# A change to a kernel

A Trainium2 kernel in raw Bass. Each change is traced through the code before it is run; then its result is given, and at the end why.

## The inputs

From the reference program:

~~~python
kernel_name = 'mk_adaln_ffn_d2_seqx_r8_c5d1bc'
~~~

The reference program's inputs, by name, type and shape:

~~~text
x: float32 [64, 32, 512]
cond_128: float32 [64, 128]
fside_S_0: float32 [32]
L0_cond_W0: float32 [128, 128]
L0_cond_b0: float32 [128]
L0_cond_W1: float32 [128, 128]
L0_cond_b1: float32 [128]
L0_cond_W2: float32 [128, 8]
L0_cond_b2: float32 [8]
L0_cond_weight: float32 [8, 32, 32, 1]
L0_cond_bias_k: float32 [8, 32]
L0_ffn_gate_w: float32 [8, 512]
L0_ffn_base_w: float32 [512, 512]
L0_ffn_base_b: float32 [512]
L0_ffn_lora_A: float32 [8, 16, 512]
L0_ffn_lora_B: float32 [8, 512, 16]
L1_cond_weight: float32 [32, 8, 9]
L1_cond_c_weight: float32 [32, 128]
L1_ffn_router_w: float32 [4, 512]
L1_ffn_A: float32 [4, 16, 512]
L1_ffn_B: float32 [4, 512, 16]
~~~

## The kernel

This version passes the check below. Parts that the changes do not touch are left out, as marked.

~~~python
from contextlib import ExitStack
import concourse.bass as bass
from concourse import mybir
F32 = mybir.dt.float32
F32R = mybir.dt.float32r
ALU = mybir.AluOpType
ACT = mybir.ActivationFunctionType
AX_X = mybir.AxisListType.X
def two_layer_mixer(nc: bass.Bass, x, cond, fside, W0, b0, W1, b1, W2, b2, mix_w, mix_b,
                    gate_w, base_w, base_b, lora_A, lora_B, conv_w, ctx_w, router_w, A1, B1, out):
    P = 128
    NB, C, D = x.shape
    TT = NB * C // P
    BT = P // C
    TG = 4
    G = TT // TG
    DC = D // P
    CD = cond.shape[1]
    K0 = W2.shape[1]
    E0, R, _ = lora_A.shape
    ER0 = E0 * R
    LG = ER0 + E0
    E1 = router_w.shape[0]
    ER1 = E1 * R
    PJ = ER1 + E1
    CI, TAPS = conv_w.shape[1:]
    PAD = TAPS // 2
    TA = 5
    TB = TAPS - TA
# ... lines 30 to 34 left out
    with ExitStack() as ctx:
        def sb(name, shape, dt=F32):
            return ctx.enter_context(nc.sbuf_tensor(name, shape, dt))
        def sem(name):
            return ctx.enter_context(nc.semaphore(name))
        ident = sb("ident", [P, P])
# ... lines 41 to 54 left out
        mixw_s = x1[0:K0, 0:C * C // D, :].rearrange("k t d -> k (t d)")
# ... lines 56 to 77 left out
        att3 = sb("att3", [NB, 3, 32])
        att3T = sb("att3T", [P, NB], F32R)
        attT = sb("attT", [K0, NB])
        mixT = sb("mixT", [P, TT, P])
# ... lines 82 to 86 left out
        pj_sum = sb("pj_sum", [P, PJ])
# ... lines 88 to 112 left out
        mixw3 = zh[:, :, :, :].rearrange("p t k e -> p (t k e)")[:, 0:C * C]
# ... lines 114 to 117 left out
        def gate_tiles(n, e):
            return dict(top=sb(f"top{n}", [P, TG]), above=sb(f"above{n}", [P, TG, e, 2, e]),
                        eq=sb(f"eq{n}", [P, TG, e, e]), rank=sb(f"rank{n}", [P, TG, e]),
                        dif=sb(f"dif{n}", [P, TG, e]), ex=sb(f"ex{n}", [P, TG, e]),
                        kept=sb(f"kept{n}", [P, TG, e]), tot=sb(f"tot{n}", [P, TG]),
                        inv=sb(f"inv{n}", [P, TG]), w=sb(f"w{n}", [P, TG, e]))
        gate0 = gate_tiles(0, E0)
        gate1 = gate_tiles(1, E1)
        ps = ctx.enter_context(nc.psum_tensor("ps", [P, 8, 512], F32))
        TP0, TP1, ZA, ZB, PR, Y = 0, 1, 2, 3, 4, 5
        MISC = 3
# ... lines 129 to 131 left out
        in_cond, in_w0, in_b0, in_w1, in_b1, in_w2, in_b2, in_mixw, in_mixb = (
            sem(f"in_{n}") for n in ("cond", "w0", "b0", "w1", "b1", "w2", "b2", "mixw", "mixb"))
# ... lines 134 to 139 left out
        att_max, att_exp, att_inv, att_ok, att3_zero, attT_mm, att3_hi, att3_ok, attT_ok = (
            sem(n) for n in ("att_max", "att_exp", "att_inv", "att_ok", "att3_zero", "attT_mm",
                             "att3_hi", "att3_ok", "attT_ok"))
        mixw3_zero, mixw3_hi, mixw3_ok, warm_ok, lgT_mm, lg_ok = (
            sem(n) for n in ("mixw3_zero", "mixw3_hi", "mixw3_ok", "warm_ok", "lgT_mm", "lg_ok"))
        mixb_mm, mixb_ok, ctx_mm, ctx_ok, mixw_mm, mixw_a, mixw_v = (
            sem(n) for n in ("mixb_mm", "mixb_ok", "ctx_mm", "ctx_ok", "mixw_mm", "mixw_a", "mixw_v"))
        sum_mm, sum_ok, mix_zero, tap_ok, pad_ok = (
            sem(n) for n in ("sum_mm", "sum_ok", "mix_zero", "tap_ok", "pad_ok"))
        inner_ok = sem("inner_ok")
        prep_mm, prep_hi, prep_ok = sem("prep_mm"), sem("prep_hi"), sem("prep_ok")
        c0_mm, c0_full, c0_hi, c0_lo, lg_mm, lg_out = (
            sem(n) for n in ("c0_mm", "c0_full", "c0_hi", "c0_lo", "lg_mm", "lg_out"))
# ... lines 153 to 162 left out
        def lg_unit(c0):
            moves = []
            for n, c in enumerate((c0, c0 + 1)):
                moves.append((n * LG, la_s[:, c * P:(c + 1) * P]))
                moves.append((n * LG + ER0, gw_s[:, c * P:(c + 1) * P]))
            return dict(need=[(in_lg, 32)], moves=moves, n=2 * LG,
                        full=lgT[:, c0:c0 + 2, :].rearrange("p c e -> p (c e)"))
        def base_unit(c):
            return dict(need=[(in_base, 16)], n=D, hi=base_h[:, c, :], lo=base_l[:, c, :],
                        moves=[(o * P, base_s[:, o, c * P:(c + 1) * P]) for o in range(DC)])
        def ctxw_unit():
            return dict(need=[(in_ctx, 16)], moves=[(0, ctxw_s[:, :])], full=ctxwT[:, :], n=P)
        def lb_unit():
            return dict(need=[(inner_ok, 1)], n=D, hi=lb_h[:, :], lo=lb_l[:, :], spread=DC,
                        moves=[(o * P, lb_s[:, o, :, :].rearrange("p e r -> p (e r)")) for o in range(DC)])
        def pj_unit(c, k0, k1):
            return dict(need=[(in_a1, 32), (pad_ok, 1)], n=(k1 - k0) * PJ,
                        hi=pj_h[:, c, k0:k1, :].rearrange("p k e -> p (k e)"),
                        lo=pj_l[:, c, k0:k1, :].rearrange("p k e -> p (k e)"),
                        moves=[((k - k0) * PJ, a1_s[:, c * P + 2 * PAD - k:c * P + 2 * PAD - k + P])
                               for k in range(k0, k1)])
        def tap_unit(k0, k1):
            return dict(need=[(tap_ok, TAPS)], n=(k1 - k0) * P,
                        hi=tap_h[:, k0:k1, :].rearrange("p k e -> p (k e)"),
                        lo=tap_l[:, k0:k1, :].rearrange("p k e -> p (k e)"),
                        moves=[((k - k0) * P, tapm[:, k, :]) for k in range(k0, k1)])
        def b1e_unit():
            return dict(need=[(inner_ok, 3)], n=D, hi=b1e_h[:, :], lo=b1e_l[:, :], spread=DC,
                        moves=[(o * P, b1e_s[:, o, :, :, :].rearrange("p a e r -> p (a e r)"))
                               for o in range(DC)])
        lg_units = [lg_unit(0), lg_unit(2)]
        for u, bank in zip(lg_units, (TP0, ZA)):
            u["bank"], u["src"] = bank, ps[:, bank, 0:u["n"]]
        units = [base_unit(c) for c in range(DC)] + [ctxw_unit(), lb_unit()]
        units += [pj_unit(c, *k) for c in range(DC) for k in ((0, TA), (TA, TAPS))]
        units += [tap_unit(k, k + 3) for k in range(0, TAPS, 3)] + [b1e_unit()]
        N1 = len(units)
        PREP_BANKS = (TP1, ZA, Y, Y + 1, Y + 2)
        for n, u in enumerate(units):
            u["bank"] = PREP_BANKS[n % len(PREP_BANKS)]
            before = [m for m in range(n) if units[m]["bank"] == u["bank"]]
            u["after"] = before[-1] + 1 if before else 0
            u["his"] = sum("hi" in v for v in units[:n + 1])
            u["src"] = ps[:, u["bank"], 0:u["n"]]
            if "spread" in u:
                u["src"] = u["src"].rearrange("p (o q) -> p q o", o=u["spread"])
                u["hi"], u["lo"] = (v.rearrange("p (q o) -> p q o", o=u["spread"]) for v in (u["hi"], u["lo"]))
        NBASE, NCTX, NPJ = DC, DC + 1, DC + 2 + 2 * DC
        late = list(range(N1))
        late.insert(late.index(NPJ) + 1, "pj_sum")
        late.insert(late.index(NCTX) + 2, "ctx")
        late.insert(late.index(NBASE) + 1, "base_sum")
        shares = [late[len(late) * t // TG:len(late) * (t + 1) // TG] for t in range(TG)]
        def copy_mix_blocks(copy, quads):
            for q in quads:
                for j in range(BT):
                    src = ps[q * C:(q + 1) * C, PR, :].rearrange("p (m n) -> p m n", n=NB)[:, :, j:NB:BT]
                    last = copy(mixT[j * C:(j + 1) * C, :, j * C + q:(j + 1) * C:BT], src.rearrange("p m n -> p n m"))
            return last
        def mw_half(where, half, a):
            rows = slice(half * ER1, (half + 1) * ER1)
            if where is ps:
                return ps[rows, TP1, 0:TG // 2 * P].rearrange("p (q n) -> p q n", n=P)
            return mwT[rows, :].rearrange("p (q a n) -> p q a n", a=2, n=P)[:, :, a, :]
        block = ctx.enter_context(nc.Block())
        @block.sync
        def _(sp):
            def load_x(g, t):
                sp.dma_start(xr[:, t, :], x_h[g, t]).then_inc(x_in[t], 16)
            def refill(g):
                for t in range(TG):
                    sp.wait_ge(c0_mm, TG * (g - 1) + t + 1)
                    sp.wait_ge(xb_ok, TG * (g - 1) + t + 1)
                    load_x(g, t)
            def store(g):
                for t in range(TG):
                    sp.wait_ge(out_ok, TG * (g + 1) + t + 1)
                    sp.dma_start(out_h[g, t], outb[:, t, :]).then_inc(out_done[t], 16)
            sp.dma_start(cond_s[:, :], cond).then_inc(in_cond, 16)
            sp.dma_start(w0_s[:, :], W0).then_inc(in_w0, 16)
            sp.dma_start(b0_s[:, :], b0.rearrange("(p a) -> p a", a=1)).then_inc(in_b0, 16)
            sp.dma_start(w1_s[:, :], W1).then_inc(in_w1, 16)
            sp.dma_start(mixw_s[:, :], mix_w.rearrange("k o i a -> k (o i a)")).then_inc(in_mixw, 16)
            sp.dma_start(b1_s[:, :], b1.rearrange("(p a) -> p a", a=1)).then_inc(in_b1, 16)
            sp.dma_start(w2_s[:, :], W2).then_inc(in_w2, 16)
            sp.dma_start(b2_s[:, :], b2.rearrange("(a k) -> a k", a=1)).then_inc(in_b2, 16)
            sp.dma_start(la_s[:, :], lora_A.rearrange("e r d -> (e r) d")).then_inc(in_lg, 16)
            sp.dma_start(gw_s[:, :], gate_w).then_inc(in_lg, 16)
            load_x(0, 0)
            sp.dma_start(mixb_s[:, :, :], mix_b.unsqueeze(1).to_broadcast([K0, BT, C])).then_inc(in_mixb, 16)
            sp.dma_start(base_s[:, :, :], base_w.rearrange("(o p) d -> p o d", p=P)).then_inc(in_base, 16)
            load_x(0, 1)
            sp.dma_start(ctxw_s[:, :], ctx_w.partition_broadcast(BT)).then_inc(in_ctx, 16)
            load_x(0, 2)
            sp.dma_start(lb_in, lora_B.rearrange("e (p o) r -> p e (o r)", p=P)).then_inc(in_lb, 16)
            load_x(0, 3)
            sp.dma_start(a1_s[0:ER1, PAD:PAD + D], A1.rearrange("e r d -> (e r) d")).then_inc(in_a1, 16)
            sp.dma_start(a1_s[ER1:PJ, PAD:PAD + D], router_w).then_inc(in_a1, 16)
            sp.dma_start(conv_s[:, :, :], conv_w.partition_broadcast(BT)).then_inc(in_conv, 16)
            sp.dma_start(fside_s[:, :], fside.rearrange("(p a) -> p a", a=1).partition_broadcast(BT)).then_inc(in_fside, 16)
            sp.dma_start(b1e_in, B1.rearrange("e (p o) r -> p e (o r)", p=P)).then_inc(in_b1e, 16)
            for t in range(TG):
                sp.sem_inc(out_done[t], 16)
            refill(1)
            with nc.sync.Fori(1, G - 1) as i:
                refill(i + 1)
                store(i - 1)
            store(G - 2)
            store(G - 1)
            for t in range(TG):
                sp.wait_ge(out_done[t], 16 * (G + 1))
        @block.gpsimd
        def _(pool):
            nc.gpsimd.memset(warm[:, :], 0.0).then_inc(warm_ok, 1)
            nc.gpsimd.memset(ident[:, :], 0.0).then_inc(const_step, 1)
            pool.wait_ge(const_step, 1)
            nc.gpsimd.affine_select(out=ident[:, :], in_=ident[:, :], compare_op=ALU.not_equal, fill=1.0,
                                    base=0, pattern=[[-1, P]], channel_multiplier=1).then_inc(consts, 1)
            nc.gpsimd.memset(ones[:, :], 1.0).then_inc(consts, 1)
            nc.gpsimd.memset(mixw3.bitcast(F32), 0.0).then_inc(mixw3_zero, 1)
            nc.gpsimd.memset(att3[:, :, :], 0.0).then_inc(att3_zero, 1)
            nc.gpsimd.memset(mixT[:, :, :], 0.0).then_inc(mix_zero, 1)
            nc.gpsimd.memset(ones_r[:, :].bitcast(F32), 1.0).then_inc(consts, 1)
            nc.gpsimd.memset(lower[:, :, :], 1.0).then_inc(const_step, 1)
# ... lines 287 to 309 left out
            for n in range(2):
                nc.gpsimd.tensor_copy(b1e_s[:, :, n, :, :],
                                      b1e_in.rearrange("p e (o r) -> p o e r", r=R)).then_inc(inner_ok, 1)
            def bias_x(i, t, l1):
                pool.wait_ge(x_in[t], 16 * (i + 1))
                if l1:
                    pool.wait_ge(x1_ok, TG * (i - 1) + t + 1)
                nc.gpsimd.tensor_tensor(xb[:, t, :], xr[:, t, :], baseb_s[:, :], ALU.add).then_inc(xb_step, 1)
                pool.wait_ge(bias_ok, TG * i + t + 1)
                pool.wait_ge(xb_step, TG * i + t + 1)
                nc.gpsimd.tensor_tensor(xb[:, t, :], xb[:, t, :], xb_b[:, :], ALU.add).then_inc(xb_ok, 1)
            def context(p, after):
                if after:
                    pool.wait_ge(pj_ok, p)
                nc.gpsimd.tensor_tensor(pj_ctx[:, :, :], pj_sum[:, :].unsqueeze(1).to_broadcast([P, TG, PJ]),
                                        ctxbias[:, bass.ds(TG * p, TG)].unsqueeze(2).to_broadcast([P, TG, PJ]),
                                        ALU.mult).then_inc(pj_ctx_ok, 1)
            pool.wait_ge(in_baseb, 16)
            for t in range(TG):
                bias_x(0, t, False)
            pool.wait_ge(sum_ok, 3)
            pool.wait_ge(ctx_ok, 1)
            context(0, False)
            with nc.gpsimd.Fori(1, G) as i:
                for t in range(TG):
# ... lines 335 to 337 left out
        def _(act):
            def prep(n):
                u = units[n]
                if "hi" in u:
                    act.wait_ge(prep_mm, n + 1)
                    nc.scalar.activation(u["hi"], u["src"], ACT.Copy).then_inc(prep_hi, 1)
            act.wait_ge(warm_ok, 1)
            nc.scalar.activation(warm[:, :], warm[:, :], ACT.Gelu)
            act.wait_ge(in_b0, 16)
            act.wait_ge(h1_mm, 1)
            nc.scalar.activation(h1T[:, :], ps[:, MISC, 0:NB], ACT.Gelu, bias=b0_s[:, :]).then_inc(h1_ok, 1)
            act.wait_ge(in_b1, 16)
            act.wait_ge(h2_mm, 1)
            nc.scalar.activation(h2T[:, :], ps[:, MISC, 0:NB], ACT.Gelu, bias=b1_s[:, :]).then_inc(h2_ok, 1)
            act.wait_ge(att_max, 1)
            nc.scalar.activation(att_e[:, :], ps[0:NB, Y, 0:K0], ACT.Exp, bias=att_m[:, :],
                                 accum_out=att_s[:, :]).then_inc(att_exp, 1)
            for n, u in enumerate(lg_units):
                act.wait_ge(lgT_mm, n + 1)
                nc.scalar.activation(u["full"], u["src"], ACT.Copy).then_inc(lg_ok, 1)
            act.wait_ge(mixw_mm, 1)
            act.wait_ge(mix_zero, 1)
            copy_mix_blocks(nc.scalar.copy, (0, 1)).then_inc(mixw_a, 1)
            act.wait_ge(sum_mm, 1)
            nc.scalar.activation(lg_sum[:, :], ps[:, MISC, 0:LG], ACT.Copy).then_inc(sum_ok, 1)
            def late_step(n):
                if n == "base_sum":
                    act.wait_ge(sum_mm, 2)
                    nc.scalar.activation(base_sum[:, :], ps[:, MISC, 0:D], ACT.Copy).then_inc(sum_ok, 1)
                elif n == "pj_sum":
                    act.wait_ge(sum_mm, 3)
                    nc.scalar.activation(pj_sum[:, :], ps[:, MISC, 0:PJ], ACT.Copy).then_inc(sum_ok, 1)
                elif n != "ctx":
                    prep(n)
            def bias_term(i, t, first):
                if not first:
                    act.wait_ge(xb_ok, TG * i + t)
                nc.scalar.activation(xb_b[:, :], base_sum[:, :], ACT.Copy,
                                     scale=mixbias[:, bass.ds(TG * i + t, 1)]).then_inc(bias_ok, 1)
            def keep_x1(i, t):
                act.wait_ge(out_ok, TG * (i - 1) + t + 1)
                act.wait_ge(x1_ok, TG * (i - 1) + t + 1)
                nc.scalar.activation(x1p[:, t, :], x1[:, t, :], ACT.Copy).then_inc(x1p_ok, 1)
            def phase1(i, l0, l1, shares=None):
                p = i - 1
                for t in range(TG):
                    if l0:
                        act.wait_ge(c0_mm, TG * i + t + 1)
                        nc.scalar.activation(c0f[:, t, :], ps[:, TP0, :], ACT.Copy).then_inc(c0_full, 1)
                    for n in (shares[t] if shares else ()):
                        late_step(n)
                    if l1:
                        if t + 1 < TG:
                            act.wait_ge(x1T_mm, TG * p + t + 2)
                            nc.scalar.activation(x1Th[:, (t + 1) % 2, :], ps[:, TP1, :], ACT.Copy).then_inc(x1T_hi, 1)
                        act.wait_ge(za_mm, TG * p + t + 1)
                        nc.scalar.activation(zh[:, t, 0:TA, :].rearrange("p k e -> p (k e)"),
                                             ps[:, ZA, 0:TA * PJ], ACT.Copy).then_inc(za_hi, 1)
                        act.wait_ge(zb_mm, TG * p + t + 1)
                        nc.scalar.activation(zh[:, t, TA:TAPS, :].rearrange("p k e -> p (k e)"),
                                             ps[:, ZB, 0:TB * PJ], ACT.Copy).then_inc(zb_hi, 1)
                        keep_x1(i, t)
                        if l0:
                            bias_term(i, t, False)
                if shares:
                    act.wait_ge(mixb_ok, 1)
                    for t in range(TG):
                        bias_term(0, t, t == 0)
            def phase2(i, l0, l1):
                if l0:
                    act.wait_ge(dif0_ok, i + 1)
                    nc.scalar.activation(gate0["ex"][:, :, :], gate0["dif"][:, :, :], ACT.Exp).then_inc(ex0_ok, 1)
                if l1:
                    act.wait_ge(dif1_ok, i)
                    nc.scalar.activation(gate1["ex"][:, :, :], gate1["dif"][:, :, :], ACT.Exp).then_inc(ex1_ok, 1)
                if l0:
                    act.wait_ge(lwT_mm, i + 1)
                    nc.scalar.activation(lwTh[:, :], ps[:, TP0, :], ACT.Copy).then_inc(lwT_hi, 1)
                if l1:
                    act.wait_ge(mwT_mm, i)
                    for a in range(2):
                        nc.scalar.activation(mw_half(mwT, 0, a), mw_half(ps, a, a), ACT.Copy).then_inc(mwT_hi, 1)
                if l0:
                    act.wait_ge(x1T_mm, TG * i + 1)
                    nc.scalar.activation(x1Th[:, 0, :], ps[:, TP1, :], ACT.Copy).then_inc(x1T_hi, 1)
            phase1(0, True, False, shares)
            phase2(0, True, False)
            with nc.scalar.Fori(1, G) as i:
                phase1(i, True, True)
                phase2(i, True, True)
            phase1(G, False, True)
            phase2(G, False, True)
        @block.vector
        def _(dve):
            def prep(n):
                u = units[n]
                if "hi" in u:
                    dve.wait_ge(prep_hi, u["his"])
                    nc.vector.tensor_tensor(u["lo"], u["src"], u["hi"].bitcast(F32), ALU.subtract).then_inc(prep_ok, 1)
                else:
                    dve.wait_ge(prep_mm, n + 1)
                    nc.vector.tensor_copy(u["full"], u["src"]).then_inc(prep_ok, 1)
            dve.wait_ge(condT_mm, 1)
            nc.vector.tensor_copy(condT[:, :], ps[:, MISC, 0:NB]).then_inc(condT_ok, 1)
            dve.wait_ge(in_mixw, 16)
            dve.wait_ge(mixw3_zero, 1)
            for n in range(2):
                nc.vector.tensor_copy(mixw3[32 * n:32 * n + K0, :], mixw_s).then_inc(mixw3_hi, 1)
            dve.wait_ge(att_mm, 1)
            nc.vector.reduce_max(att_m[:, :], ps[0:NB, Y, 0:K0], AX_X, negate=True).then_inc(att_max, 1)
            dve.wait_ge(att_exp, 1)
            nc.vector.reciprocal(att_r[:, :], att_s[:, :]).then_inc(att_inv, 1)
            dve.wait_ge(att_inv, 1)
            dve.wait_ge(att3_zero, 1)
            nc.vector.tensor_scalar(att3[:, :, 0:K0], att_e[:, :].unsqueeze(1).to_broadcast([NB, 3, K0]),
                                    att_r[:, 0:1], None, ALU.mult).then_inc(att_ok, 1)
            dve.wait_ge(mixw3_hi, 1)
            nc.vector.tensor_tensor(mixw3[64:64 + K0, :], mixw_s, mixw3[0:K0, :].bitcast(F32),
                                    ALU.subtract).then_inc(mixw3_ok, 1)
            dve.wait_ge(attT_mm, 1)
            nc.vector.tensor_copy(att3T[0:64 + K0, :], ps[0:64 + K0, MISC, 0:NB]).then_inc(att3_hi, 1)
            dve.wait_ge(att3_hi, 1)
            nc.vector.tensor_tensor(att3T[32:32 + K0, :], ps[32:32 + K0, MISC, 0:NB],
                                    att3T[32:32 + K0, :].bitcast(F32), ALU.subtract).then_inc(att3_ok, 1)
            nc.vector.tensor_copy(attT[:, :], ps[0:K0, MISC, 0:NB]).then_inc(attT_ok, 1)
            dve.wait_ge(mixw_mm, 1)
            dve.wait_ge(mix_zero, 1)
            copy_mix_blocks(nc.vector.tensor_copy, (2, 3)).then_inc(mixw_v, 1)
            dve.wait_ge(mixb_mm, 1)
            for j in range(BT):
                last = nc.vector.tensor_copy(mixbias[j * C:(j + 1) * C, :], ps[j * C:(j + 1) * C, Y + 1, j:NB:BT])
            last.then_inc(mixb_ok, 1)
            dve.wait_ge(consts, 4)
            dve.wait_ge(mixb_ok, 1)
            dve.wait_ge(sum_ok, 1)
            def gates(i, g, logits, e, scale, step_sem, dif_ok, ex_ok, n0, out_w):
                count = [0]
                def step(ins):
                    count[0] += 1
                    ins.then_inc(step_sem, 1)
                    dve.wait_ge(step_sem, n0 + count[0])
# ... lines 479 to 484 left out
                nc.vector.tensor_tensor(g["dif"][:, :, :], logits,
                                        g["top"][:, :].unsqueeze(2).to_broadcast([P, TG, e]),
                                        ALU.subtract).then_inc(dif_ok, 1)
                low = lower[:, 0:e, 0:e].unsqueeze(1).to_broadcast([P, TG, e, e])
                step(nc.vector.tensor_tensor(above[:, :, :, 1, :], g["eq"][:, :, :, :], low, ALU.mult))
# ... lines 490 to 499 left out
            GATE_STEPS = 7
            def minus_hi(lo, bank, hi):
                return nc.vector.tensor_tensor(lo, bank, hi.bitcast(F32), ALU.subtract)
            def late_step(n):
                if n == "ctx":
                    dve.wait_ge(ctx_mm, 1)
                    dve.wait_ge(in_fside, 16)
                    for j in range(BT):
                        rows = slice(j * C, (j + 1) * C)
                        last = nc.vector.tensor_scalar(ctxbias[rows, :], ps[rows, MISC, j:NB:BT],
                                                       fside_s[rows, 0:1], None, ALU.add)
                    last.then_inc(ctx_ok, 1)
                elif n not in ("base_sum", "pj_sum"):
                    prep(n)
            def phase1(i, l0, l1, shares=None):
                p = i - 1
                for t in range(TG):
                    if l0:
                        dve.wait_ge(c0_full, TG * i + t + 1)
                        nc.vector.tensor_copy(c0h[:, t, :], c0f[:, t, :]).then_inc(c0_hi, 1)
                        dve.wait_ge(c0_hi, TG * i + t + 1)
                        minus_hi(c0l[:, t, :], c0f[:, t, :], c0h[:, t, :]).then_inc(c0_lo, 1)
                    for n in (shares[t] if shares else ()):
                        late_step(n)
                    if l1:
                        if t + 1 < TG:
                            dve.wait_ge(x1T_hi, TG * p + t + 2)
                            minus_hi(x1Tl[:, (t + 1) % 2, :], ps[:, TP1, :], x1Th[:, (t + 1) % 2, :]).then_inc(x1T_lo, 1)
                        dve.wait_ge(za_hi, TG * p + t + 1)
                        minus_hi(zl[:, t, 0:TA, :].rearrange("p k e -> p (k e)"), ps[:, ZA, 0:TA * PJ],
                                 zh[:, t, 0:TA, :].rearrange("p k e -> p (k e)")).then_inc(za_lo, 1)
                        dve.wait_ge(zb_hi, TG * p + t + 1)
                        minus_hi(zl[:, t, TA:TAPS, :].rearrange("p k e -> p (k e)"), ps[:, ZB, 0:TB * PJ],
                                 zh[:, t, TA:TAPS, :].rearrange("p k e -> p (k e)")).then_inc(zb_lo, 1)
                    if l0:
                        dve.wait_ge(lg_mm, TG * i + t + 1)
                        nc.vector.scalar_tensor_tensor(out=lgs[:, t, :], in0=lg_sum[:, :],
                                                       scalar=mixbias[:, bass.ds(TG * i + t, 1)],
                                                       in1=ps[:, PR, 0:LG], op0=ALU.mult, op1=ALU.add).then_inc(lg_out, 1)
            def phase2(i, l0, l1):
                p = i - 1
                if l0:
                    dve.wait_ge(lg_out, TG * (i + 1))
                    gates(i + 1, gate0, lgs[:, :, ER0:LG], E0, SCALE0, gate0_step, dif0_ok, ex0_ok,
                          GATE_STEPS * i, None)
                    nc.vector.tensor_tensor(lw[:, :, :].rearrange("p t (e r) -> p t e r", r=R),
                                            lgs[:, :, 0:ER0].rearrange("p t (e r) -> p t e r", r=R),
                                            gate0["w"][:, :, :].unsqueeze(3).to_broadcast([P, TG, E0, R]),
                                            ALU.mult).then_inc(lw_ok, 1)
                if l1:
                    dve.wait_ge(pj_mm, i)
                    dve.wait_ge(pj_ctx_ok, i)
                    nc.vector.tensor_tensor(pj[:, :, :], ps[:, PR, 0:TG * PJ].rearrange("p (t e) -> p t e", e=PJ),
                                            pj_ctx[:, :, :], ALU.add).then_inc(pj_ok, 1)
                    dve.wait_ge(pj_ok, i)
                    gates(i, gate1, pj[:, :, ER1:PJ], E1, SCALE1, gate1_step, dif1_ok, ex1_ok,
                          GATE_STEPS * p, None)
                    nc.vector.tensor_tensor(mw[:, :, :].rearrange("p t (e r) -> p t e r", r=R),
                                            pj[:, :, 0:ER1].rearrange("p t (e r) -> p t e r", r=R),
                                            gate1["w"][:, :, :].unsqueeze(3).to_broadcast([P, TG, E1, R]),
                                            ALU.mult).then_inc(mw_ok, 1)
                if l0:
                    dve.wait_ge(lwT_hi, i + 1)
                    minus_hi(lwTl[:, :], ps[:, TP0, :], lwTh[:, :]).then_inc(lwT_lo, 1)
                def make_x1(t):
                    dve.wait_ge(y_mm, TG * i + t + 1)
                    dve.wait_ge(xb_ok, TG * i + t + 1)
                    if l1:
                        dve.wait_ge(x1p_ok, TG * p + t + 1)
                    nc.vector.tensor_tensor(x1[:, t, :], ps[:, y_bank[t], :], xb[:, t, :], ALU.add).then_inc(x1_ok, 1)
                def make_out(t):
                    dve.wait_ge(d_mm, TG * p + t + 1)
                    dve.wait_ge(x1p_ok, TG * p + t + 1)
                    dve.wait_ge(out_done[t], 16 * i)
                    nc.vector.tensor_tensor(outb[:, t, :], ps[:, ZA + t % 2, :], x1p[:, t, :], ALU.add).then_inc(out_ok, 1)
                if l0:
                    for t in range(TG - 1):
                        make_x1(t)
                if l1:
                    for a in range(2):
                        dve.wait_ge(mwT_hi, 2 * p + a + 1)
                        minus_hi(mw_half(mwT, 1, a), mw_half(ps, a, a), mw_half(mwT, 0, a)).then_inc(mwT_lo, 1)
                    make_out(0)
                    make_out(1)
                if l0:
                    dve.wait_ge(x1T_hi, TG * i + 1)
                    minus_hi(x1Tl[:, 0, :], ps[:, TP1, :], x1Th[:, 0, :]).then_inc(x1T_lo, 1)
                if l0:
                    make_x1(TG - 1)
                if l1:
                    make_out(2)
                    make_out(3)
            dve.sem_inc(out_ok, TG)
            phase1(0, True, False, shares)
            phase2(0, True, False)
            with nc.vector.Fori(1, G) as i:
                phase1(i, True, True)
                phase2(i, True, True)
            phase1(G, False, True)
            phase2(G, False, True)
        @block.tensor
        def _(pe):
            def prep(n):
                u = units[n]
                for s, v in u["need"]:
                    pe.wait_ge(s, v)
                if u["after"]:
                    pe.wait_ge(prep_ok, u["after"])
                elif u["bank"] == Y + 1:
                    pe.wait_ge(mixb_ok, 1)
                transposes(u).then_inc(prep_mm, 1)
            def transposes(u):
                for col, src in u["moves"]:
                    rows, cols = src.shape
                    last = nc.tensor.transpose(ps[0:cols, u["bank"], col:col + rows], src, ident[0:rows, 0:rows])
                return last
            pe.wait_ge(consts, 1)
            pe.wait_ge(in_cond, 16)
            nc.tensor.transpose(ps[:, MISC, 0:NB], cond_s[:, :], ident[0:NB, 0:NB]).then_inc(condT_mm, 1)
            pe.wait_ge(in_w0, 16)
            pe.wait_ge(condT_ok, 1)
            nc.tensor.matmul(ps[:, MISC, 0:NB], w0_s[:, :], condT[:, :], start=True, stop=True).then_inc(h1_mm, 1)
            pe.wait_ge(in_w1, 16)
            pe.wait_ge(h1_ok, 1)
            nc.tensor.matmul(ps[:, MISC, 0:NB], w1_s[:, :], h1T[:, :], start=True, stop=True).then_inc(h2_mm, 1)
            pe.wait_ge(consts, 2)
            pe.wait_ge(in_b2, 16)
            nc.tensor.matmul(ps[0:NB, Y, 0:K0], ones[0:1, 0:NB], b2_s[:, :], start=True, stop=False)
            pe.wait_ge(in_w2, 16)
            pe.wait_ge(h2_ok, 1)
            nc.tensor.matmul(ps[0:NB, Y, 0:K0], h2T[:, :], w2_s[:, :], start=False, stop=True).then_inc(att_mm, 1)
            pe.wait_ge(in_lg, 32)
            for u in lg_units:
                transposes(u).then_inc(lgT_mm, 1)
            pe.wait_ge(att_ok, 1)
            nc.tensor.transpose(ps[0:96, MISC, 0:NB], att3[:, :, :].rearrange("b n k -> b (n k)"),
                                ident[0:NB, 0:NB]).then_inc(attT_mm, 1)
            pe.wait_ge(mixw3_ok, 1)
            pe.wait_ge(mixw3_hi, 2)
            pe.wait_ge(att3_ok, 1)
            for m in range(C * C // P):
                last = nc.tensor.matmul(ps[:, PR, m * NB:(m + 1) * NB], mixw3[0:64 + K0, m * P:(m + 1) * P],
                                        att3T[0:64 + K0, :], start=True, stop=True)
            last.then_inc(mixw_mm, 1)
            pe.wait_ge(in_mixb, 16)
            pe.wait_ge(attT_ok, 1)
            nc.tensor.matmul(ps[:, Y + 1, 0:NB], mixb_s[:, :, :].rearrange("k j o -> k (j o)"), attT[:, :],
                             start=True, stop=True).then_inc(mixb_mm, 1)
            pe.wait_ge(lg_ok, 2)
            for c in range(DC):
                last = nc.tensor.matmul(ps[:, MISC, 0:LG], ones[:, :], lgT[:, c, :], start=c == 0, stop=c == DC - 1)
            last.then_inc(sum_mm, 1)
            pe.wait_ge(mixw_a, 1)
            pe.wait_ge(mixw_v, 1)
            def hi_lo(dst, stationary, moving, start=True, stop=True):
                n = len(stationary)
                for c in range(n):
                    (sh, sl), (mh, ml) = stationary[c], moving[c]
                    nc.tensor.matmul(dst, sh, mh, start=start and c == 0, stop=False)
                    end = stop and c == n - 1
                    last = nc.tensor.matmul(dst, sh, ml, start=False, stop=end and sl is None)
                    if sl is not None:
                        last = nc.tensor.matmul(dst, sl, mh, start=False, stop=end)
                return last
            def transpose_x1(t):
                for c in range(DC):
                    last = nc.tensor.transpose(ps[:, TP1, c * P:(c + 1) * P], x1[:, t, c * P:(c + 1) * P], ident[:, :])
                last.then_inc(x1T_mm, 1)
            def project_x1(t, bank, k0, k1):
                s = t % 2
                cols = [slice(c * P, (c + 1) * P) for c in range(DC)]
                return hi_lo(ps[:, bank, 0:(k1 - k0) * PJ],
                             [(x1Th[:, s, c], x1Tl[:, s, c]) for c in cols],
                             [(pj_h[:, c, k0:k1, :].rearrange("p k e -> p (k e)"),
                               pj_l[:, c, k0:k1, :].rearrange("p k e -> p (k e)")) for c in range(DC)])
            def base(t):
                cols = [slice(c * P, (c + 1) * P) for c in range(DC)]
                hi_lo(ps[:, y_bank[t], :], [(c0h[:, t, c], c0l[:, t, c]) for c in cols],
                      [(base_h[:, c, :], base_l[:, c, :]) for c in range(DC)], stop=False)
            def experts0(t):
                cols = slice(t * P, (t + 1) * P)
                hi_lo(ps[:, y_bank[t], :], [(lwTh[:, cols], lwTl[:, cols])], [(lb_h[:, :], lb_l[:, :])],
                      start=False).then_inc(y_mm, 1)
            def experts1(t):
                cols = slice(t * P, (t + 1) * P)
                nc.tensor.matmul(ps[:, ZA + t % 2, :], mwT[:, cols], b1e_h[:, :], start=True, stop=False)
                nc.tensor.matmul(ps[:, ZA + t % 2, :], mwT[:, cols], b1e_l[:, :], start=False,
                                 stop=True).then_inc(d_mm, 1)
            def late_step(n):
                if n == "base_sum":
                    pe.wait_ge(consts, 3)
                    pe.wait_ge(prep_ok, NBASE)
                    pe.wait_ge(sum_ok, 1)
                    hi_lo(ps[:, MISC, 0:D], [(ones_r[:, :], None)] * DC,
                          [(base_h[:, c, :], base_l[:, c, :]) for c in range(DC)]).then_inc(sum_mm, 1)
                elif n == "ctx":
                    pe.wait_ge(prep_ok, NCTX)
                    pe.wait_ge(sum_ok, 2)
                    nc.tensor.matmul(ps[:, MISC, 0:NB], ctxwT[:, :], condT[:, :], start=True, stop=True).then_inc(ctx_mm, 1)
                elif n == "pj_sum":
                    pe.wait_ge(prep_ok, NPJ)
                    pe.wait_ge(ctx_ok, 1)
                    hi_lo(ps[:, MISC, 0:PJ], [(ones_r[:, :], None)] * DC,
                          [(pj_h[:, c, PAD, :], pj_l[:, c, PAD, :]) for c in range(DC)]).then_inc(sum_mm, 1)
                else:
                    prep(n)
            def phase1(i, l0, l1, shares=None):
                p = i - 1
                for t in range(TG):
                    if l0:
                        pe.wait_ge(x_in[t], 16 * (i + 1))
                        if t:
                            pe.wait_ge(c0_full, TG * i + t)
                        for c in range(DC):
                            last = nc.tensor.matmul(ps[:, TP0, c * P:(c + 1) * P], xr[:, t, c * P:(c + 1) * P],
                                                    mixT[:, bass.ds(TG * i + t, 1), :].rearrange("p a o -> p (a o)"),
                                                    start=True, stop=True)
                        last.then_inc(c0_mm, 1)
                    for n in (shares[t] if shares else ()):
                        late_step(n)
                    if l1:
                        pe.wait_ge(x1T_lo, TG * p + t + 1)
                        if t + 1 < TG:
                            transpose_x1(t + 1)
                        if t:
                            pe.wait_ge(za_lo, TG * p + t)
                        else:
                            pe.wait_ge(out_ok, TG * p + 3)
                        project_x1(t, ZA, 0, TA).then_inc(za_mm, 1)
                        if t:
                            pe.wait_ge(zb_lo, TG * p + t)
                        else:
                            pe.wait_ge(out_ok, TG * p + 4)
                        project_x1(t, ZB, TA, TAPS).then_inc(zb_mm, 1)
                    if l0:
                        pe.wait_ge(c0_full, TG * i + t + 1)
                        if t:
                            pe.wait_ge(lg_out, TG * i + t)
                        for c in range(DC):
                            last = nc.tensor.matmul(ps[:, PR, 0:LG], c0f[:, t, c * P:(c + 1) * P], lgT[:, c, :],
                                                    start=c == 0, stop=c == DC - 1)
                        last.then_inc(lg_mm, 1)
                if shares:
                    pe.wait_ge(prep_ok, N1)
            def phase2(i, l0, l1):
                p = i - 1
                if l0:
                    pe.wait_ge(c0_lo, TG * i + 1)
                    base(0)
                if l1:
                    pe.wait_ge(zb_lo, TG * i)
                    if l0:
                        pe.wait_ge(lg_out, TG * (i + 1))
                    hi_lo(ps[:, PR, 0:TG * PJ], [(tap_h[:, k, :], tap_l[:, k, :]) for k in range(TAPS)],
                          [(zh[:, :, k, :], zl[:, :, k, :]) for k in range(TAPS)]).then_inc(pj_mm, 1)
                if l0:
                    pe.wait_ge(c0_lo, TG * i + 2)
                    base(1)
                    pe.wait_ge(lw_ok, i + 1)
                    for t in range(TG):
                        last = nc.tensor.transpose(ps[:, TP0, t * P:(t + 1) * P], lw[:, t, :], ident[:, :])
                    last.then_inc(lwT_mm, 1)
                    pe.wait_ge(c0_lo, TG * i + 3)
                    base(2)
                    pe.wait_ge(lwT_lo, i + 1)
                    for t in range(TG - 1):
                        experts0(t)
                if l1:
                    pe.wait_ge(mw_ok, i)
                    for q in range(TG // 2):
                        last = nc.tensor.transpose(ps[:, TP1, q * P:(q + 1) * P],
                                                   mw[:, 2 * q:2 * q + 2, :].rearrange("p a e -> p (a e)"), ident[:, :])
                    last.then_inc(mwT_mm, 1)
                if l0:
                    pe.wait_ge(c0_lo, TG * i + 4)
                    pe.wait_ge(x1_ok, TG * i + 1)
                    base(3)
                if l1:
                    for t in range(2):
                        pe.wait_ge(mwT_lo, 2 * p + t + 1)
                        experts1(t)
                if l0:
                    transpose_x1(0)
                    experts0(3)
                if l1:
                    for t in (2, 3):
                        pe.wait_ge(out_ok, TG * i + t - 1)
                        experts1(t)
            phase1(0, True, False, shares)
            phase2(0, True, False)
            with nc.tensor.Fori(1, G) as i:
                phase1(i, True, True)
                phase2(i, True, True)
            phase1(G, False, True)
            phase2(G, False, True)
_INS = ["x", "cond_128", "fside_S_0", "L0_cond_W0", "L0_cond_b0", "L0_cond_W1", "L0_cond_b1", "L0_cond_W2",
        "L0_cond_b2", "L0_cond_weight", "L0_cond_bias_k", "L0_ffn_gate_w", "L0_ffn_base_w", "L0_ffn_base_b",
        "L0_ffn_lora_A", "L0_ffn_lora_B", "L1_cond_weight", "L1_cond_c_weight", "L1_ffn_router_w",
        "L1_ffn_A", "L1_ffn_B"]
_OUTS = [((64, 32, 512), "float32")]
def kernel(**inputs):
    import numpy as _np
    import concourse.bacc as _bacc
    from concourse import mybir as _mybir
    from concourse.bass_utils import run_bass_kernel_spmd as _run
    nc = _bacc.Bacc("TRN2", target_bir_lowering=False, num_devices=1)
    arrays, args = {}, []
    for name in _INS:
        a = _np.ascontiguousarray(inputs[name])
        arrays[f"in_{name}_dram"] = a
        args.append(nc.dram_tensor(f"in_{name}_dram", a.shape, _mybir.dt.from_np(a.dtype), kind="ExternalInput").ap())
    for i, (shape, dtype) in enumerate(_OUTS):
        dt = _mybir.dt.from_np(_np.dtype(dtype))
        args.append(nc.dram_tensor(f"out_{i}_dram", shape, dt, kind="ExternalOutput").ap())
# ... lines 814 to 817 left out
~~~

## The check

Each version is built for the chip and then run in the instruction-level simulator with its race detector on. The run must end, and the outputs must be finite and agree with the reference within bounds. A version can fail by a data race, a semaphore race, a deadlock, NaN or inf, wrong values, a read of memory that it has not written, or a refusal by the build. The simulator fills memory that was never written with NaN and refuses most reads of bytes that still belong to an earlier tile.

## Change 1, to the kernel above

~~~diff
--- before.py
+++ after.py
@@ -207,17 +207,17 @@
             if "spread" in u:
                 u["src"] = u["src"].rearrange("p (o q) -> p q o", o=u["spread"])
                 u["hi"], u["lo"] = (v.rearrange("p (q o) -> p q o", o=u["spread"]) for v in (u["hi"], u["lo"]))
-        NBASE, NCTX, NPJ = DC, DC + 1, DC + 2 + 2 * DC
+        NBASE, NCTX, NLB, NPJ = DC, DC + 1, DC + 2, DC + 2 + 2 * DC
         late = list(range(N1))
-        late.insert(late.index(NPJ) + 1, "pj_sum")
+        late.append("pj_sum")
         late.insert(late.index(NCTX) + 2, "ctx")
         late.insert(late.index(NBASE) + 1, "base_sum")
         shares = [late[len(late) * t // TG:len(late) * (t + 1) // TG] for t in range(TG)]
-        def copy_mix_blocks(copy, quads):
+        def copy_mix_blocks(copy, quads, tiles):
             for q in quads:
                 for j in range(BT):
-                    src = ps[q * C:(q + 1) * C, PR, :].rearrange("p (m n) -> p m n", n=NB)[:, :, j:NB:BT]
-                    last = copy(mixT[j * C:(j + 1) * C, :, j * C + q:(j + 1) * C:BT], src.rearrange("p m n -> p n m"))
+                    src = ps[q * C:(q + 1) * C, PR, :].rearrange("p (m n) -> p m n", n=NB)[:, :, j:NB:BT][:, :, tiles]
+                    last = copy(mixT[j * C:(j + 1) * C, tiles, j * C + q:(j + 1) * C:BT], src.rearrange("p m n -> p n m"))
             return last
         def mw_half(where, half, a):
             rows = slice(half * ER1, (half + 1) * ER1)
@@ -241,8 +241,8 @@
             sp.dma_start(cond_s[:, :], cond).then_inc(in_cond, 16)
             sp.dma_start(w0_s[:, :], W0).then_inc(in_w0, 16)
             sp.dma_start(b0_s[:, :], b0.rearrange("(p a) -> p a", a=1)).then_inc(in_b0, 16)
+            sp.dma_start(mixw_s[:, :], mix_w.rearrange("k o i a -> k (o i a)")).then_inc(in_mixw, 16)
             sp.dma_start(w1_s[:, :], W1).then_inc(in_w1, 16)
-            sp.dma_start(mixw_s[:, :], mix_w.rearrange("k o i a -> k (o i a)")).then_inc(in_mixw, 16)
             sp.dma_start(b1_s[:, :], b1.rearrange("(p a) -> p a", a=1)).then_inc(in_b1, 16)
             sp.dma_start(w2_s[:, :], W2).then_inc(in_w2, 16)
             sp.dma_start(b2_s[:, :], b2.rearrange("(a k) -> a k", a=1)).then_inc(in_b2, 16)
@@ -357,7 +357,8 @@
                 nc.scalar.activation(u["full"], u["src"], ACT.Copy).then_inc(lg_ok, 1)
             act.wait_ge(mixw_mm, 1)
             act.wait_ge(mix_zero, 1)
-            copy_mix_blocks(nc.scalar.copy, (0, 1)).then_inc(mixw_a, 1)
+            for tiles in (slice(0, TG), slice(TG, TT)):
+                copy_mix_blocks(nc.scalar.copy, (0, 1), tiles).then_inc(mixw_a, 1)
             act.wait_ge(sum_mm, 1)
             nc.scalar.activation(lg_sum[:, :], ps[:, MISC, 0:LG], ACT.Copy).then_inc(sum_ok, 1)
             def late_step(n):
@@ -399,14 +400,15 @@
                         keep_x1(i, t)
                         if l0:
                             bias_term(i, t, False)
-                if shares:
-                    act.wait_ge(mixb_ok, 1)
-                    for t in range(TG):
-                        bias_term(0, t, t == 0)
+                    if shares and t:
+                        act.wait_ge(mixb_ok, 1)
+                        bias_term(0, t - 1, t == 1)
             def phase2(i, l0, l1):
                 if l0:
                     act.wait_ge(dif0_ok, i + 1)
                     nc.scalar.activation(gate0["ex"][:, :, :], gate0["dif"][:, :, :], ACT.Exp).then_inc(ex0_ok, 1)
+                if not l1:
+                    bias_term(0, TG - 1, False)
                 if l1:
                     act.wait_ge(dif1_ok, i)
                     nc.scalar.activation(gate1["ex"][:, :, :], gate1["dif"][:, :, :], ACT.Exp).then_inc(ex1_ok, 1)
@@ -443,6 +445,9 @@
             dve.wait_ge(mixw3_zero, 1)
             for n in range(2):
                 nc.vector.tensor_copy(mixw3[32 * n:32 * n + K0, :], mixw_s).then_inc(mixw3_hi, 1)
+            dve.wait_ge(mixw3_hi, 1)
+            nc.vector.tensor_tensor(mixw3[64:64 + K0, :], mixw_s, mixw3[0:K0, :].bitcast(F32),
+                                    ALU.subtract).then_inc(mixw3_ok, 1)
             dve.wait_ge(att_mm, 1)
             nc.vector.reduce_max(att_m[:, :], ps[0:NB, Y, 0:K0], AX_X, negate=True).then_inc(att_max, 1)
             dve.wait_ge(att_exp, 1)
@@ -451,9 +456,6 @@
             dve.wait_ge(att3_zero, 1)
             nc.vector.tensor_scalar(att3[:, :, 0:K0], att_e[:, :].unsqueeze(1).to_broadcast([NB, 3, K0]),
                                     att_r[:, 0:1], None, ALU.mult).then_inc(att_ok, 1)
-            dve.wait_ge(mixw3_hi, 1)
-            nc.vector.tensor_tensor(mixw3[64:64 + K0, :], mixw_s, mixw3[0:K0, :].bitcast(F32),
-                                    ALU.subtract).then_inc(mixw3_ok, 1)
             dve.wait_ge(attT_mm, 1)
             nc.vector.tensor_copy(att3T[0:64 + K0, :], ps[0:64 + K0, MISC, 0:NB]).then_inc(att3_hi, 1)
             dve.wait_ge(att3_hi, 1)
@@ -462,7 +464,8 @@
             nc.vector.tensor_copy(attT[:, :], ps[0:K0, MISC, 0:NB]).then_inc(attT_ok, 1)
             dve.wait_ge(mixw_mm, 1)
             dve.wait_ge(mix_zero, 1)
-            copy_mix_blocks(nc.vector.tensor_copy, (2, 3)).then_inc(mixw_v, 1)
+            for tiles in (slice(0, TG), slice(TG, TT)):
+                copy_mix_blocks(nc.vector.tensor_copy, (2, 3), tiles).then_inc(mixw_v, 1)
             dve.wait_ge(mixb_mm, 1)
             for j in range(BT):
                 last = nc.vector.tensor_copy(mixbias[j * C:(j + 1) * C, :], ps[j * C:(j + 1) * C, Y + 1, j:NB:BT])
@@ -599,6 +602,7 @@
             phase2(G, False, True)
         @block.tensor
         def _(pe):
+            KB = (4, 1, 2, 2, 3)
             def prep(n):
                 u = units[n]
                 for s, v in u["need"]:
@@ -613,27 +617,35 @@
                     rows, cols = src.shape
                     last = nc.tensor.transpose(ps[0:cols, u["bank"], col:col + rows], src, ident[0:rows, 0:rows])
                 return last
+            def keep_busy(n):
+                for _ in range(n):
+                    nc.tensor.matmul(ps[:, Y + 2, 0:P], ident[:, :], ident[:, :], start=True, stop=True)
             pe.wait_ge(consts, 1)
+            keep_busy(KB[0])
             pe.wait_ge(in_cond, 16)
             nc.tensor.transpose(ps[:, MISC, 0:NB], cond_s[:, :], ident[0:NB, 0:NB]).then_inc(condT_mm, 1)
+            keep_busy(KB[1])
             pe.wait_ge(in_w0, 16)
             pe.wait_ge(condT_ok, 1)
             nc.tensor.matmul(ps[:, MISC, 0:NB], w0_s[:, :], condT[:, :], start=True, stop=True).then_inc(h1_mm, 1)
+            keep_busy(KB[2])
             pe.wait_ge(in_w1, 16)
             pe.wait_ge(h1_ok, 1)
             nc.tensor.matmul(ps[:, MISC, 0:NB], w1_s[:, :], h1T[:, :], start=True, stop=True).then_inc(h2_mm, 1)
+            keep_busy(KB[3])
             pe.wait_ge(consts, 2)
             pe.wait_ge(in_b2, 16)
             nc.tensor.matmul(ps[0:NB, Y, 0:K0], ones[0:1, 0:NB], b2_s[:, :], start=True, stop=False)
             pe.wait_ge(in_w2, 16)
             pe.wait_ge(h2_ok, 1)
             nc.tensor.matmul(ps[0:NB, Y, 0:K0], h2T[:, :], w2_s[:, :], start=False, stop=True).then_inc(att_mm, 1)
+            keep_busy(KB[4])
+            pe.wait_ge(att_ok, 1)
+            nc.tensor.transpose(ps[0:96, MISC, 0:NB], att3[:, :, :].rearrange("b n k -> b (n k)"),
+                                ident[0:NB, 0:NB]).then_inc(attT_mm, 1)
             pe.wait_ge(in_lg, 32)
             for u in lg_units:
                 transposes(u).then_inc(lgT_mm, 1)
-            pe.wait_ge(att_ok, 1)
-            nc.tensor.transpose(ps[0:96, MISC, 0:NB], att3[:, :, :].rearrange("b n k -> b (n k)"),
-                                ident[0:NB, 0:NB]).then_inc(attT_mm, 1)
             pe.wait_ge(mixw3_ok, 1)
             pe.wait_ge(mixw3_hi, 2)
             pe.wait_ge(att3_ok, 1)
@@ -735,12 +747,13 @@
                         pe.wait_ge(c0_full, TG * i + t + 1)
                         if t:
                             pe.wait_ge(lg_out, TG * i + t)
+                        elif shares:
+                            pe.wait_ge(mixw_a, 2)
+                            pe.wait_ge(mixw_v, 2)
                         for c in range(DC):
                             last = nc.tensor.matmul(ps[:, PR, 0:LG], c0f[:, t, c * P:(c + 1) * P], lgT[:, c, :],
                                                     start=c == 0, stop=c == DC - 1)
                         last.then_inc(lg_mm, 1)
-                if shares:
-                    pe.wait_ge(prep_ok, N1)
             def phase2(i, l0, l1):
                 p = i - 1
                 if l0:
@@ -786,7 +799,9 @@
                         pe.wait_ge(out_ok, TG * i + t - 1)
                         experts1(t)
             phase1(0, True, False, shares)
+            pe.wait_ge(prep_ok, NLB)
             phase2(0, True, False)
+            pe.wait_ge(prep_ok, N1)
             with nc.tensor.Fori(1, G) as i:
                 phase1(i, True, True)
                 phase2(i, True, True)
~~~

### Trace

1. The diff, hunk by hunk.
   - Constants: adds `NLB = DC + 2`, moves "pj_sum" to the end of `late`, and gives `copy_mix_blocks` a `tiles` slice.
   - Sync: `mixw_s` load moves ahead of `w1_s`.
   - ACT: two tile-halves of mix copies, each incrementing `mixw_a`; `bias_term(0, ...)` spread over t = 1..3 and phase2(0).
   - DVE: `mixw3` subtract moved earlier; two halves incrementing `mixw_v`.
   - PE: `keep_busy` into bank Y+2 = 7; the attT transpose goes before the `lg_units` transposes.
   - PE: waits for `mixw_a`/`mixw_v` 2 before the first `lg`; the wait `prep_ok >= N1` leaves phase1 and returns after `phase2(0)`, with `prep_ok >= NLB` in between.

2. Sizes. The output is 64 x 32 x 512, so NB = 64, C = 32, D = 512, TT = 16, BT = 4, G = 4, DC = 4. `tap_unit(k, k + 3)` over `range(0, TAPS, 3)` slices without overrun only for a multiple of 3. TA = 5, a centred `PAD = TAPS // 2` and one bank per ZB give TAPS = 9. Units: base 0-3, ctxw 4, lb 5, pj 6-13, tap 14-16, b1e 17; N1 = 18, NLB = 6, NPJ = 14.

3. Mix halves. Does a matmul read a `mixT` tile not yet copied? Phase1(0) uses tiles 0..3, and PE has waited `mixw_a` 1 and `mixw_v` 1, which cover `slice(0, 4)`. Tiles 4..15 are read in the loop, after `mixw_a` 2 and `mixw_v` 2 at t = 0. Those same waits precede the `lg` write of bank PR = 4, which the second halves still read. In the source, `[:, :, tiles]` selects n, the same axis as the destination's tile axis. The `elif shares` on t = 0 holds exactly there.

4. The early `mixw3` subtract. It reads rows 0..K0 written by the first copy, behind `mixw3_hi` 1, and `mixw_s` behind `in_mixw`. Its rows start at 64 and were zeroed behind `mixw3_zero`. PE waits `mixw3_ok`. Nothing between depends on its later place.

5. `keep_busy`. Operands are F32 SBUF `ident`, complete at `consts` 1; output is 128 columns of bank 7. The next user of bank 7 is unit 4's transpose, also on PE, and the Trainium skill's TensorE page says MATMULs start and complete in program order. No other engine reads bank 7 before `prep_mm` 5. Clean.

6. attT before `lg_units`: can this make a cycle? The transpose waits for `att_ok`, which needs `att_exp` from ACT; ACT raises it before waiting on `lgT_mm`. Bank MISC = 3 was last read by the h2 Gelu, and `h2_ok` was waited. No cycle and no overlap.

7. `bias_term` spread. At t = 1 ACT runs `base_sum` (in `shares[1]`) and then waits `mixb_ok`. `bias_term(0, 1)` at t = 2 waits `xb_ok` 1, which Pool raises after `bias_ok` 1. Tile 2 waits 2 at t = 3; tile 3 waits 3 in phase2(0). `if not l1` is true for phase2(0) alone, since the final call has l1 True. The four increments of `bias_ok` remain. Pool's earlier lines are partly left out; no cycle shows in the printed lines.

8. The shares. `late` is 0,1,2,3,4,base_sum,5,6,ctx,7,...,17,pj_sum: 21 entries, cut at 5, 10, 15. So `shares[3]` = 13,14,15,16,17,pj_sum. Banks `PREP_BANKS[n % 5]`: 13 in bank 6, 14 in 7, 15 in 1, 16 in 2, 17 in 5.

9. What does PE know of the readers of units 14-17 when phase2(0) begins? The PE waits after unit 17's transposes are: `prep_ok` 14 and `ctx_ok` 1 (pj_sum), `c0_full` 4, `lg_out` 3, then `prep_ok` 6, already met, then `c0_lo` 1 in front of `base(0)` and `c0_lo` 2 in front of `base(1)`.
   - DVE raises `c0_lo` 4 before its `shares[3]` steps, and `lg_out` 3 at the end of t = 2.
   - ACT raises `c0_full` 4 before its `shares[3]` steps.
   - So none of these reaches `prep_hi`/`prep_ok` of units 14..17. The unit-internal "after" waits reach at most 13 (unit 17: last in bank 5 is 12).

10. Which banks do `base(0)` and `base(1)` write? `y_bank` is left out. In the loop, ZA and ZB serve the experts and z, TP0 the lwT transposes, TP1 x1T and mwT, PR the tap sums; `PREP_BANKS` names Y, Y+1, Y+2. That leaves 5, 6, 7 for `y_bank`, and `base(3)` waiting only on x1 tile 0 shows tile 3 reuses tile 0's bank, with tiles 0..2 distinct. Of banks 5, 6, 7 only bank 6 is finished (unit 13, covered by `prep_ok` 14). Two distinct banks for tiles 0 and 1 therefore include 5 or 7.

11. Following it: if `y_bank[0]` is 5, PE issues unit 17's transposes, pj_sum, `lg` for t = 3, then `base(0)` with start=True into bank 5. ACT must still copy unit 17 from bank 5 to `b1e_h` after `prep_mm` 18, and DVE must subtract from it after `prep_hi`. If bank 7 is hit instead, unit 14 is in the same place. The Trainium skill's PSUM page says engines on one bank x quadrant collide and semaphores must guard by bank. The removed `pe.wait_ge(prep_ok, N1)` was the line that ordered this; it now stands after `phase2(0)`.

12. The rest of phase2(0). `lw_ok` 1 comes from DVE after all its prep steps in program order, each lo step behind `prep_hi`; so the lwT transposes, `base(2)`, `experts0` and `transpose_x1(0)` into TP1 are ordered after units 14-17. `lb_h` and `lb_l` are unit 5, covered by NLB. Taps and b1e are used only in the loop, after N1. The exposure is limited to `base(0)` and `base(1)`.

13. Weighing. Steps 3 to 7 close, with no deadlock visible. The unordered pair in steps 9-11 exists on every schedule as a missing ordering, whether or not the accesses overlap in time. Overwritten `b1e` or tap values would be a secondary effect. The exact `y_bank` is unseen, but every assignment consistent with the printed lines touches 5 or 7. The forecast is a race between a PE write and ACT/DVE reads of a PSUM bank.

Verdict before the run: it fails with a data race (chance of passing: 7 in 100).

### Result

The version failed with a data race.

~~~text
PsumBankConflict: PSUM bank conflict (core 0): PE WRITE(ps) and the earlier DVE READ(ps) both use PSUM bank 5, partitions 0-31, and nothing orders them: the earlier instruction is DVE instruction #63 and engine PE is only synchronized with DVE instructions through #59.
Prior Instruction I-668 : DVE TensorTensor wait:S[prep_hi]>=17 out=[dt.float32r@b1e_l_set:[[512, 128], [1, 512]]] in=[dt.float32@ps_set+2560:[[4096, 128], [1, 128], [128, 4]], dt.float32@b1e_h_set:[[512, 128], [1, 512]]] op=AluOpType.subtract  update:S[prep_ok]++1
Current Instruction I-1235 :  PE Matmult wait:S[c0_lo]>=1 out=[dt.float32@ps_set+2560:[[4096, 128], [1, 512]]] in=[dt.float32r@base_h_set:[[2048, 128], [1, 512]], dt.float32r@c0h_set:[[2048, 128], [1, 128]]] start_tensor_calc=True stop_tensor_calc=False tile_size=(128, 128) tile_position=(0, 0) 
~~~

## Trying a fix

Step 11 found it: DVE #63 is unit 17's subtract (`prep_hi` 17, offset 2560, bank 5), the PE write is `base(0)`, and #59 is unit 13's. Unit 17 needs a bank outside Y..Y+2; TP1 preserves the early start, and its reuse wait, `prep_ok` 16, also covers unit 14.

~~~diff
--- before.py
+++ after.py
@@ -200,5 +200,5 @@
         PREP_BANKS = (TP1, ZA, Y, Y + 1, Y + 2)
         for n, u in enumerate(units):
-            u["bank"] = PREP_BANKS[n % len(PREP_BANKS)]
+            u["bank"] = PREP_BANKS[0 if n == N1 - 1 else n % len(PREP_BANKS)]
             before = [m for m in range(n) if units[m]["bank"] == u["bank"]]
             u["after"] = before[-1] + 1 if before else 0
~~~

Unit 17 then waits `prep_ok` 16, so PE knows units 0 to 15 are read; banks 5, 6 and 7 are free before `base(0)`. Units 16 and 17 sit in banks 2 and 1. Bank 1 is next written by `transpose_x1(0)`, behind `lw_ok`, which follows every DVE prep step. The new wait closes no cycle, as ACT and DVE reach unit 15 first. A hidden fault in left-out lines is the remaining risk. Chance of passing: 88 in 100.

The patched version passed the check.

The pass confirms the cause and that `base(0)` no longer meets unit 17; it proves no single hunk of change 1, and the patched version was not run on a chip. The patch cures the fault. It adds some order: unit 17's transposes wait for unit 15's readers, not only for unit 12's, so `base(0)` may still be issued before units 16 and 17 are read, but not before unit 15 is. "Unit 17 needs a bank outside Y..Y+2" is too strong: waiting for `prep_ok` 18 before `phase2(0)` would also do, though it puts back the order that change 1 had moved.

## Why change 1 failed

The waits in front of a TensorE write must together cover other engines' last accesses to the bank and quadrants written, as well as the operands read; no single wait need do both: `prep_ok` 6 served only the operands. Before the change, `pe.wait_ge(prep_ok, N1)` ended `phase1(0)`. On a chip, the Trainium skill's PSUM page makes a TensorE write beside a VectorE read of one bank and quadrant an error; a late read would also take base sums for b1e (not run).

The trace in hindsight. Steps 9 to 11 decided it, and their counts hold. Steps 10 and 11 rested on the left-out `y_bank`; the message settles that `base(0)` writes bank 5. The ACT copy of unit 17 is equally unordered with that write, though the message does not name it.

The other branch, unit 14 in bank 7, was not reported; in the patched version `prep_ok` 16 covers that unit. Step 12 says taps and b1e are used "only in the loop"; `phase2(G, False, True)` uses them too, also after `N1`. Step 10 says that `base(3)` waits only on x1 tile 0; it also waits for `c0_lo` 4, which guards its operand and leaves the inference about the bank as it was. Steps 1 and 3 call the two tile slices halves; they hold 4 and 12 of the 16 tiles.

To carry over. When a wait for all preparatory units is weakened or moved later, list the bank of each unit beyond the new count, with its pending readers, and find what orders the next TensorE write to that bank; a wait sized for the operands need not cover the banks.
